# A change to a kernel

A Trainium2 kernel in raw Bass for eight cores. Each change is traced through the code before it is run; then its result is given, and at the end why.

## The inputs

From the reference program:

~~~python
kernel_name = 'mk_conv_preact_d2_conv_nchw512_ab1c07'
_drawn_inputs = setup_inputs
def setup_inputs(seed: int = 0):
    np.random.seed(seed)
    _w = jnp.asarray
    def _rec_inputs():
        import jax
        import jax.numpy as jnp
        _gk = jax.random.key(seed)
        x = -0.0002928 + 1 * jax.random.normal(jax.random.fold_in(_gk, 1), (8, 512, 32, 32), jnp.float32)
        return x
    x = _rec_inputs()
    def _L0_conv_setup():
        import jax, jax.numpy as jnp
        import numpy as np
        DIM = 512
        NUM_HEADS = 8
        KEY_DIM = 64
        VALUE_DIM = 64
        key = jax.random.key(seed)
        k1, k2, k3, k4, k5 = jax.random.split(key, 5)
        s = DIM ** (-0.5)
        x = jax.random.normal(k1, (8, DIM, 32, 32), dtype=jnp.float32)
        query_proj = jax.random.normal(k2, (NUM_HEADS, KEY_DIM, DIM), dtype=jnp.float32) * s
        key_proj = jax.random.normal(k3, (DIM, KEY_DIM), dtype=jnp.float32) * s
        value_proj = jax.random.normal(k4, (DIM, VALUE_DIM), dtype=jnp.float32) * s
        out_proj = jax.random.normal(k5, (DIM, NUM_HEADS, VALUE_DIM), dtype=jnp.float32) * s
        return {'x': x, 'query_proj': query_proj, 'key_proj': key_proj, 'value_proj': value_proj, 'out_proj': out_proj}
    _L0_conv_all = _L0_conv_setup()
    _L0_conv_in = {k: v for k, v in _L0_conv_all.items() if k in ('query_proj', 'key_proj', 'value_proj', 'out_proj', )}
    del _L0_conv_all
    def _L1_conv_setup():
        import jax, jax.numpy as jnp
        import numpy as np
        key = jax.random.key(seed)
        k1, k2, k3, k4, k5 = jax.random.split(key, 5)
        B, Cin, H, W = (64, 512, 28, 28)
        Cout, Rout, Rin, KH, KW = (512, 128, 128, 3, 3)
        scale = 0.05
        return {'x': jax.random.normal(k1, (B, Cin, H, W), dtype=jnp.float32), 'first_factor': jax.random.normal(k2, (Rin, Cin), dtype=jnp.float32) * scale, 'core_tensor': jax.random.normal(k3, (Rout, Rin, KH, KW), dtype=jnp.float32) * scale, 'last_factor': jax.random.normal(k4, (Cout, Rout), dtype=jnp.float32) * scale, 'bias': jax.random.normal(k5, (Cout,), dtype=jnp.float32) * scale}
    _L1_conv_all = _L1_conv_setup()
    _L1_conv_in = {k: v for k, v in _L1_conv_all.items() if k in ('first_factor', 'core_tensor', 'last_factor', 'bias', )}
    del _L1_conv_all
    return {
        "x": x,
        "L0_conv_query_proj": _L0_conv_in["query_proj"],
        "L0_conv_key_proj": _L0_conv_in["key_proj"],
        "L0_conv_value_proj": _L0_conv_in["value_proj"],
        "L0_conv_out_proj": _L0_conv_in["out_proj"],
        "L1_conv_first_factor": _L1_conv_in["first_factor"],
        "L1_conv_core_tensor": _L1_conv_in["core_tensor"],
        "L1_conv_last_factor": _L1_conv_in["last_factor"],
        "L1_conv_bias": _L1_conv_in["bias"],
    }
def setup_inputs(seed=0):
    import zlib
    import numpy as np
    out = dict(_drawn_inputs(seed))
    spreads = {}
    factors = {}
    for name, (base, spread) in spreads.items():
        noise = np.random.default_rng([zlib.crc32(name.encode()), seed]).standard_normal(out[name].shape)
        drawn = base * np.exp(spread * noise) if base else spread * noise
        out[name] = jnp.asarray(drawn.astype(out[name].dtype))
    for name, factor in factors.items():
        out[name] = (out[name] * factor).astype(out[name].dtype)
    return out
~~~

## The kernel

This version passes the check below. Parts that the changes do not touch are left out, as marked.

~~~python
from contextlib import ExitStack
import concourse.bass as bass
from concourse import mybir
F32 = mybir.dt.float32
F32R = mybir.dt.float32r
ALU = mybir.AluOpType
ACT = mybir.ActivationFunctionType
AX = mybir.AxisListType
P = 128
HALF = 512
EPS = 1e-5
def build_program(nc, x, kvq_w, query_w, out_w, first_w, core_w, last_w, bias_w, out):
    _, C, HGT, WID = x.shape
    N = HGT * WID
    CT = C // P
    PAIRS = 1 + query_w.shape[1]
# ... lines 17 to 19 left out
    HALVES = N // HALF
# ... lines 21 to 23 left out
    UNITS = PAIRS * HALVES
    SUBS = 2 * UNITS
    MT = N // P
    STEPS = MT // 2
# ... lines 28 to 30 left out
    PARTS = 2 * HALVES
# ... lines 32 to 40 left out
    VAR_AT, GVAR_AT = {(13, 3): 0, (14, 3): 1}, {(13, 3): 0, (14, 3): 1}
    FACTOR_HIGH_AT, PIXELS_HIGH_AT = {(14, 3): 0, (15, 1): 1}, {(14, 3): [(0, 0)], (15, 0): [(0, 1), (1, 0)], (15, 1): [(1, 1)]}
# ... lines 43 to 49 stand in the diff
    LAST_WITHIN = {(1, 5): 0, (1, 8): 1, (2, 5): 4, (2, 8): 5}
    LAST_AFTER = [(), (2, 3), range(6, RESULTS)]
    ADDED_BY_POOL = (6, 7)
# ... lines 53 to 59 stand in the diff
        def sb(name, shape, dt=F32):
            return ctx.enter_context(nc.sbuf_tensor(name, shape, dt))
        def sem(name):
            return ctx.enter_context(nc.semaphore(name))
        x1 = sb("x1", [P, CT, N])
        xh, xl = sb("xh", [P, CT, N], F32R), sb("xl", [P, CT, N], F32R)
# ... lines 66 to 70 left out
        pf = sb("pf", [P, 2, N])
# ... lines 72 to 76 left out
        kvqh, kvql = sb("kvqh", [P, CT, 2 * P], F32R), sb("kvql", [P, CT, 2 * P], F32R)
        wqh, wql = sb("wqh", [P, PAIRS - 1, CT, P], F32R), sb("wql", [P, PAIRS - 1, CT, P], F32R)
        w1h, w1l = sb("w1h", [P, CT, P], F32R), sb("w1l", [P, CT, P], F32R)
        w2h, w2l = sb("w2h", [P, TAPS, P], F32R), sb("w2l", [P, TAPS, P], F32R)
        w3h, w3l = sb("w3h", [P, C], F32R), sb("w3l", [P, C], F32R)
# ... lines 82 to 96 stand in the diff
        v_full, q_full = rbc[:, 0, :].rearrange("p (m n) -> p m n", n=KD), rbc[:, 1, :]
        kv_full = osum[:].rearrange("p a b -> p (a b)")
        centred = osum[:, 0, :]
        last_kept = [pf[:, 0, 0:HALF // 2], pf[:, 0, HALF // 2:HALF]]
# ... lines 101 to 107 left out
        st = ctx.enter_context(nc.psum_tensor("st", [P, 2, 2, HALF], F32))
        ob = ctx.enter_context(nc.psum_tensor("ob", [P, 2, HALF], F32))
        ring = ctx.enter_context(nc.psum_tensor("ring", [P, 2, HALF], F32))
        st_bank = [st[:, 0, 0, :], st[:, 0, 1, :], st[:, 1, 0, :], st[:, 1, 1, :]]
        kv_bank = st_bank[0:2]
        v_bank = ob[:, 0, :].rearrange("p (m n) -> p m n", n=KD)
        first_max_bank = [st_bank[2], st_bank[3], ob[:, 0, :]]
        sums_bank = ob[:, 0, :].rearrange("p (t n) -> p t n", t=QT)
        rec_bank = [ob[0:KD, 0, :], ob[0:KD, 1, :]]
# ... lines 117 to 123 stand in the diff
        class Norm:
            def __init__(self, name, batches):
                self.batches = [slice(*b) for b in batches]
                self.stats = sb(name + "_stats", [P, CT, PARTS, 3])
                self.dmean, self.spread = (sb(name + n, [P, CT, PARTS]) for n in ("_dm", "_sp"))
                self.neg_mean, self.vsum, self.rstd = (sb(name + n, [P, CT]) for n in ("_gm", "_vs", "_rs"))
                self.stat_done = sem(name + "_stat_done")
                self.mean_made = sem(name + "_mean_made")
                self.mean_kept = sem(name + "_mean_kept")
                self.dev_done = sem(name + "_dev_done")
                self.spread_done = sem(name + "_spread_done")
                self.var_made = sem(name + "_var_made")
                self.vsum_done = sem(name + "_vsum_done")
                self.rstd_done = sem(name + "_rstd_done")
                self.high_done = sem(name + "_high_done")
                self.low_dve = sem(name + "_low_dve")
                self.centred_done = sem(name + "_centred_done")
                self.low_pool = sem(name + "_low_pool")
                self.w_hi = sem(name + "_w_hi")
# ... lines 143 to 151 stand in the diff
        kv_made, k_hi, k_lo, kb_done, kv_kept = (sem(n) for n in ("kv_made", "k_hi", "k_lo", "kb_done", "kv_kept"))
        v_turned, v_hi, v_lo = sem("v_turned"), sem("v_hi"), sem("v_lo")
        ring_made, max_read = sem("ring_made"), sem("max_read")
        k_lo_pool = sem("k_lo_pool")
# ... lines 156 to 161 left out
        low_dve, low_pool = sem("low_dve"), sem("low_pool")
# ... lines 163 to 167 left out
        o_norm, o_hi, o_lo = sem("o_norm"), sem("o_hi"), sem("o_lo")
# ... lines 169 to 175 left out
        def ahead_tiles(s, k):
            if s == 0 and k < 2:
                return [(1, n) for n in ((2, 3, 4), (5, 6))[k]]
            if k == 3:
                return [(s + 2, n) for n in (0, 1) if s + 2 < SUBS]
            return [(s + 1, n) for n in ((2, 3), (4, 5, 6), (7,))[k] if s + 1 < SUBS]
# ... lines 182 to 190 stand in the diff
        for s in range(SUBS + 1):
            for k in range(STEPS):
                ring_items += [("max",) + item for item in ahead_tiles(s, k)]
                for kind, at in (("queries", QUERIES_AT), ("project", PROJECT_AT), ("partial", PARTIAL_AT),
# ... lines 195 to 199 left out
        for item in head:
            if item[0] == "max":
                counted.append(item)
            elif item[0] == "tile" and item[2] == CT - 1:
# ... lines 204 to 209 stand in the diff
            if item == ("queries", 2):
                return ob[:, 1, :]
            return ring[:, place[item] % 2, :]
        def query_weights(pair):
            if pair == 0:
# ... lines 215 to 221 stand in the diff
                pe.matmul(bank, wh, ah, start=(first and n == 0), stop=False)
                pe.matmul(bank, wl, ah, start=False, stop=False)
                last = pe.matmul(bank, wh, al, start=False, stop=(final and n == len(hi_lo_pairs) - 1))
# ... lines 225 to 244 left out
        def half(j):
            return slice(j * HALF, (j + 1) * HALF)
# ... lines 247 to 257 left out
        @block.sync
        def _(sp):
# ... lines 260 to 272 stand in the diff
                row = sub_queries(qb, slice(KD, KD + 1), s).bitcast(F32)
                if s < BROKEN:
                    sp.dma_start(row, nmax[:, s % 2, :].bitcast(F32)).then_inc(max_row, 16)
                else:
                    for a in range(2):
                        sp.dma_start(row[:, a, :], nmax[:, s % 2, 2 * a:2 * a + 2].bitcast(F32)).then_inc(max_row, 16)
            def spread_queries_high(u):
                sp.wait_ge(q_hi, u)
                for a in range(2):
                    src = qs[a * 64:a * 64 + 64, u % 2, 0, :].bitcast(F32)
                    sp.dma_start(qa[0:64, u % 2, a, :].bitcast(F32), src).then_inc(q_spread[a], 16)
                    sp.dma_start(qa[64:128, u % 2, a, :].bitcast(F32), src).then_inc(q_spread[a], 16)
            def spread_queries_low(u):
                sp.wait_ge(q_lo, u)
                for a in range(2):
                    sp.dma_start(qb[0:64, u % 2, a, :].bitcast(F32), qs[a * 64:a * 64 + 64, u % 2, 1, :].bitcast(F32)
                                 ).then_inc(ql_spread, 16)
            max_to_row(0)
# ... lines 291 to 299 stand in the diff
                    spread_queries_low(2)
                if (s - 1, 3) in QUERIES_AT:
# ... lines 302 to 305 left out
                if 1 <= s <= BROKEN:
                    r = (s - 1) % 2
                    sp.wait_ge(o_kept, s)
                    sp.dma_start(sumt[:, r, :], osum[64:65, r, :]).then_inc(sums_turned, 16)
                    sp.wait_ge(rec_done, s)
                    sp.dma_start(bounce[r:r + 1, :].rearrange("o (p c) -> (o p) c", c=QT), rect[:, r, :]
                                 ).then_inc(rec_stored, 16)
                    sp.wait_ge(rec_stored, s * 16)
                    if s == 1:
                        sp.wait_ge(v_lo, 1)
# ... lines 316 to 326 left out
        def _(pool):
# ... lines 328 to 347 left out
            def inverse_deviation(norm, b):
                t = norm.batches[b]
                pool.wait_ge(norm.vsum_done, b + 1)
                pool.tensor_tensor(norm.rstd[:, t], norm.vsum[:, t], neg_half[:, t], ALU.pow
                                   ).then_inc(norm.rstd_done, 1)
            def centre(norm, c, dst):
                pool.wait_ge(norm.mean_kept, norm.batch_of(c) + 1)
                if c > 0:
                    pool.wait_ge(norm.low_pool, c)
                pool.tensor_scalar(dst, x1[:, c, half(1)], norm.neg_mean[:, c:c + 1], 1.0, ALU.add, ALU.mult
                                   ).then_inc(norm.centred_done, 1)
            def centred_low(norm, c, src):
                pool.wait_ge(norm.centred_done, c + 1)
# ... lines 361 to 366 stand in the diff
                                   ALU.add, ALU.mult).then_inc(n2.centred_done, 1)
            def split(dst_hi, dst_lo, src, hi_done, lo_done, n):
                pool.tensor_scalar(dst_hi, src, 1.0, 0.0, ALU.mult, ALU.add).then_inc(hi_done, 1)
                pool.wait_ge(hi_done, n)
                pool.tensor_tensor(dst_lo, src, dst_hi.bitcast(F32), ALU.subtract).then_inc(lo_done, 1)
            def normalise(t):
                rows = slice((t % 2) * 64, (t % 2) * 64 + 64)
                pool.wait_ge(low_pool, (t + 2) * STEPS + 2)
# ... lines 375 to 377 left out
                if t % 2 == 0 and t >= 2:
                    pool.wait_ge(o_hi, t // 2)
                    pool.wait_ge(o_lo, t // 2)
# ... lines 381 to 400 stand in the diff
            pool.wait_ge(v_hi, 1)
            pool.wait_ge(v_kept, 1)
            pool.tensor_tensor(v2[:, :, 0:KD], v_full, v1[:, :, 0:KD].bitcast(F32), ALU.subtract).then_inc(v_lo, 1)
            for g in range(G):
                step = (g // STEPS, g % STEPS)
# ... lines 406 to 409 left out
                cols = slice(HALF, 2 * HALF)
                pool.tensor_tensor(pl[:, g % 2, cols], pf[:, g % 2, cols],
                                   ph[:, g % 2, cols].bitcast(F32), ALU.subtract).then_inc(low_pool, 1)
# ... lines 413 to 415 left out
                if step in CORE_WEIGHTS_AT:
                    n = CORE_WEIGHTS_AT[step]
# ... lines 418 to 426 stand in the diff
                    normalise(step[0] - 2)
                if step in GVAR_AT:
                    inverse_deviation(n2, GVAR_AT[step])
# ... lines 430 to 447 left out
        def _(act):
            def hi(dst, src, s):
                act.activation(dst, src, ACT.Copy).then_inc(s, 1)
            def centred_high(norm, c, halves=range(HALVES)):
                act.wait_ge(norm.mean_kept, norm.batch_of(c) + 1)
                for j in halves:
                    act.activation(xh[:, c, half(j)], x1[:, c, half(j)], ACT.Identity,
                                   bias=norm.neg_mean[:, c:c + 1]).then_inc(norm.high_done, 1)
            def scaled_high(norm, c, dst, src):
                act.activation(dst, src, ACT.Copy, scale=norm.rstd[:, c:c + 1]).then_inc(norm.w_hi, 1)
            def queries_high(u):
                item = ("queries", u)
                act.wait_ge(ring_made, made[item])
# ... lines 461 to 463 left out
                        act.wait_ge(q_spread[a], (u - 2) * 32)
                hi(tokens(qs[:, u % 2, 0, :]), pixels(ring_bank(item)), q_hi)
# ... lines 466 to 489 stand in the diff
                act.wait_ge(kv_made, j + 1)
# ... lines 491 to 496 stand in the diff
                hi(kb[0:KD, half(j)], kv_bank[j][0:KD, :], kb_done)
            for rows in (slice(0, KD), slice(KD, P)):
                first_queries_high(1, rows)
            queries_high(1)
            act.wait_ge(n1.w_lo, CT)
# ... lines 502 to 511 left out
            for s in range(SUBS):
                for k in range(STEPS):
                    g = s * STEPS + k
# ... lines 515 to 522 stand in the diff
                    scores = st[:, g % 2, :, :].rearrange("p a b -> p (a b)")
                    act.activation(pf[:, g % 2, :], scores, ACT.Exp).then_inc(exp_full, 1)
# ... lines 525 to 530 stand in the diff
                        u = (s - 2) // 2
                        act.wait_ge(o_norm, 2 * (u + 1))
                        hi(unit_slot(oth, u), onorm[:], o_hi)
                    if (s, k) in FACTOR_HIGH_AT:
                        c = FACTOR_HIGH_AT[s, k]
                        act.wait_ge(first_loaded, 16)
                        act.wait_ge(n2.rstd_done, c + 1)
# ... lines 538 to 545 left out
            for c in range(2, CT):
                centred_high(n2, c)
                act.wait_ge(n2.rstd_done, c + 1)
# ... lines 549 to 559 left out
            for i, n in enumerate(ADDED_BY_POOL):
                _, c, _, bank = result(n)
                act.wait_ge(last_made, n + 1)
                act.activation(last_kept[i], bank, ACT.Identity, bias=bias_col[:, c:c + 1]).then_inc(last_copied, 1)
            act.wait_ge(last_pool, len(ADDED_BY_POOL))
            store(act, ADDED_BY_POOL[0], len(ADDED_BY_POOL))
        @block.tensor
        def _(pe):
# ... lines 568 to 586 stand in the diff
                    if item[2] >= 3:
# ... lines 588 to 603 left out
                elif kind == "mean":
                    pe.wait_ge(n2.mean_kept, rest[0] + 1)
                else:
                    pe.wait_ge(n2.vsum_done, rest[0] + 1)
            def queries_tile(u, c):
                pair, j = unit_at(u)
                mm = three_pass(pe, ring_bank(("queries", u)),
                                [(*(w[:, c, :] for w in query_weights(pair)), xh[:, c, half(j)], xl[:, c, half(j)])],
                                c == 0, c == CT - 1)
                if c == CT - 1:
# ... lines 614 to 619 stand in the diff
                mm = three_pass(pe, kv_bank[j], [(kvqh[:, c, 0:P], kvql[:, c, 0:P], xh[:, c, half(j)], xl[:, c, half(j)])],
                                c == 0, c == CT - 1)
                if c == CT - 1:
                    mm.then_inc(kv_made, 1)
            def max_scores(s, n):
# ... lines 625 to 635 left out
                pe.matmul(ring_bank(item), max_queries(s, t),
                          ka[:, half(j)], start=True, stop=True).then_inc(ring_made, 1)
            def scores(g, i):
# ... lines 639 to 643 left out
                bank = st[:, g % 2, i, :]
# ... lines 645 to 655 left out
            def outputs(g, i):
                s, m = g // STEPS, 2 * (g % STEPS) + i
                bank, cols = ob[:, s % 2, :], half(i)
# ... lines 659 to 674 left out
            def first_factor_tile(c):
                pe.wait_ge(n2.w_hi, c + 1)
                for halves in ((0, 1),) if c < CT - 1 else ((0,), (1,)):
                    for j in halves:
                        pe.wait_ge(n2.high_done, 2 * c + j + 1)
                        pe.matmul(y_bank[j], w1h[:, c, :], xh[:, c, half(j)], start=(c == 0), stop=False)
                        if j == 0:
                            pe.wait_ge(n2.w_lo, c + 1)
                        pe.matmul(y_bank[j], w1l[:, c, :], xh[:, c, half(j)], start=False, stop=False)
                    for j in halves:
                        if j == 1 and c < CT - 1:
                            pe.wait_ge(n2.low_pool, c + 1)
                        else:
                            pe.wait_ge(n2.low_dve, c + j + 1)
# ... lines 689 to 691 left out
            def warm_up(times, bank):
# ... lines 693 to 729 stand in the diff
                    if (s, n) == (0, 0):
                        pe.wait_ge(k_lo, 1)
                    if (s, n) == (0, QT):
                        pe.wait_ge(k_lo_pool, 1)
# ... lines 734 to 756 left out
            for g in range(G + LAG):
# ... lines 758 to 778 left out
                if (s, k) in QUERIES_AT:
                    queries(QUERIES_AT[s, k])
# ... lines 781 to 787 stand in the diff
                    n = PARTIAL_AT[s, k]
                    ring_bank_free(("partial", n))
                    pe.wait_ge(o_lo, PAIRS + 2)
# ... lines 791 to 795 left out
                if (s, k) == (SUBS, 0):
                    pe.wait_ge(o_lo, PAIRS + 3)
# ... lines 798 to 832 left out
            def last_factor(n):
                p, c, _, bank = result(n)
# ... lines 835 to 853 left out
            for p, (start, length) in enumerate(PIECES):
                bank = z_bank[p][:, 0:length]
# ... lines 856 to 870 left out
        def _(dve):
            def lo(dst, full, high, s):
                return dve.tensor_tensor(dst, full, high.bitcast(F32), ALU.subtract).then_inc(s, 1)
            def statistics(norm, n):
                c, j = n // HALVES, n % HALVES
                dve.bn_stats(norm.stats[:, c, 2 * j:2 * j + 2, :].rearrange("p a b -> p (a b)"),
                             x1[:, c, half(j)]).then_inc(norm.stat_done, 1)
            def mean_and_spread(norm, b, bank):
# ... lines 879 to 886 stand in the diff
                                  ALU.add).then_inc(norm.dev_done, 1)
                dve.wait_ge(norm.dev_done, b + 1)
                dve.scalar_tensor_tensor(norm.spread[:, t, :], norm.dmean[:, t, :], float(N // PARTS),
                                         norm.dmean[:, t, :], ALU.mult, ALU.mult).then_inc(norm.spread_done, 1)
            def variance(norm, b, bank):
# ... lines 892 to 898 stand in the diff
                dve.scalar_tensor_tensor(xl[:, c, half(j)], x1[:, c, half(j)], norm.neg_mean[:, c:c + 1],
                                         xh[:, c, half(j)].bitcast(F32), ALU.add, ALU.subtract
                                         ).then_inc(norm.low_dve, 1)
            def scaled_low(norm, c, dst, src, high):
                dve.wait_ge(norm.rstd_done, norm.batch_of(c) + 1)
                dve.wait_ge(norm.w_hi, c + 1)
                dve.scalar_tensor_tensor(dst, src, norm.rstd[:, c:c + 1], high.bitcast(F32), ALU.mult, ALU.subtract
                                         ).then_inc(norm.w_lo, 1)
            def first_weights_low(c):
                scaled_low(n1, c, kvql[:, c, :], kvq_raw[:, c, :], kvqh[:, c, :])
# ... lines 909 to 941 left out
            def half_statistics(c, j):
                dve.wait_ge(x_loaded[c], 16)
                statistics(n1, HALVES * c + j)
            def tile_statistics(c):
# ... lines 946 to 971 stand in the diff
            lo(ka[KD:P, half(0)], kv_bank[0][0:KD, :], ka[0:KD, half(0)], k_lo)
# ... lines 973 to 999 left out
            for s in range(SUBS + 1):
                for k in range(STEPS):
# ... lines 1002 to 1017 left out
                    if (s, k) == (0, 1):
# ... lines 1019 to 1025 stand in the diff
                                          ).then_inc(o_lo, 1)
                    if (s, k) == (SUBS - 1, 2):
# ... lines 1028 to 1031 left out
                    if (s, k) in PROJECT_AT:
                        n = PROJECT_AT[s, k]
                        c, cols = piece(n)
                        dve.wait_ge(ring_made, made["project", n])
# ... lines 1036 to 1047 left out
            def add_attention(n):
                c, cols = piece(n)
# ... lines 1050 to 1081 left out
            for n in ADDED_BY_DVE:
                p, c, tile, bank = result(n)
# ... lines 1084 to 1099 left out
    core = np.asarray(L1_conv_core_tensor)
# ... lines 1101 to 1119 left out
~~~

## The check

Each version is built for the chip and then run in the instruction-level simulator with its race detector on. The run must end, and the outputs must be finite and agree with the reference within bounds. A version can fail by a data race, a semaphore race, a deadlock, NaN or inf, wrong values, a read of memory that it has not written, or a refusal by the build. The simulator fills memory that was never written with NaN and refuses most reads of bytes that still belong to an earlier tile. The race detector takes semaphore waits and drains, with what follows from them, as order. Queue order serves between TensorE's matmuls and transposes, except in the row-tile case below; on another engine it does not order a compute instruction's write after an earlier compute instruction's read, whatever the distance. It also counts as data races, when nothing orders them, two engines on one PSUM bank and 32-partition quadrant, reads included; two matmuls from different row tiles of one tiling mode into one bank and quadrant; and two Pool instructions in which different Q7 cores both read or both write the same 16 partitions, the cores being counted from each operand's start partition. A wait on an engine's compute instruction covers its earlier compute instructions. Most reads of SBUF or PSUM bytes last written under another tensor's name are refused, padding included.

## Change 1, to the kernel above

~~~diff
--- before.py
+++ after.py
@@ -43,7 +43,10 @@
     FINISHED_LOW_AT = {(15, 0): 0, (15, 1): 1}
     CENTRE_AT, CENTRED_LOW_AT = {(14, 3): 0, (15, 1): 1}, {(15, 0): 0, (15, 2): 1}
     OUT_WEIGHTS_AT = {(2 * p + 6, 0): p for p in range(PAIRS)}
-    CORE_WEIGHTS_AT = {(0, 3): 0, (1, 1): 1, (1, 3): 2}
+    CORE_WEIGHTS_AT = {(2, 3): 0, (3, 0): 1, (3, 3): 2}
+    QUERY_WEIGHTS_SCALED_AT, QUERY_WEIGHTS_HIGH_AT, QUERY_WEIGHTS_LOW_AT = (
+        {(0, 2): 1, (1, 0): 2}, {(0, 3): 1, (1, 1): 2}, {(0, 3): 1, (1, 2): 2})
+    UNIT_ORDER = [(0, 0), (0, 1)] + [(p, 0) for p in range(1, PAIRS)] + [(p, 1) for p in range(1, PAIRS)]
     LAST_WEIGHTS_AT = (0, 1)
     PIECES = [(0, HALF), (HALF, HALF // 2), (HALF + HALF // 2, HALF // 2)]
     RESULTS = len(PIECES) * CT
@@ -53,7 +56,7 @@
     STORED_BY_SYNC = [(0, 1), (1, 1), (2, 1), (3, 1), (4, 2), (8, 2), (10, 2)]
     Z_LOW_AFTER = {1: 1, 5: 2}
     ADDED_BY_DVE = [n for n in range(RESULTS) if n not in ADDED_BY_POOL]
-    WARM_BEFORE_MEAN, WARM_BEFORE_VARIANCE, WARM_BEFORE_PRODUCTS = (12, 4), 4, 2
+    WARM_FIRST, WARM_BESIDE_NORM = 12, (2, 3, 2, 2, 2)
     WARM_BEFORE_FIRST_FACTOR = 2
     ctx = ExitStack()
     with ctx:
@@ -82,15 +85,14 @@
         wo_raw = sb("wo_raw", [P, PAIRS, C])
         core_raw = sb("core_raw", [P, TAPS, P])
         ident = sb("ident", [P, P])
-        neg_avg, avg_var = sb("neg_avg", [P, P]), sb("avg_var", [P, P])
+        neg_avg, avg_var, avg_all = sb("neg_avg", [P, P]), sb("avg_var", [P, P]), sb("avg_all", [P, P])
         eps_part = sb("eps_part", [P, 2 * PARTS])
         bias_col = sb("bias_col", [P, CT])
         neg_half = sb("neg_half", [P, CT])
         nmax2 = sb("nmax2", [P, QT, 2])
         nmax = sb("nmax", [P, 2, QT], F32R)
         sumt, rect = sb("sumt", [P, 2, QT]), sb("rect", [P, 2, QT])
-        wq_raw = pf[:].rearrange("p a b -> p (a b)")[:, 0:(PAIRS - 1) * C].rearrange(
-            "p (q t n) -> p q t n", q=PAIRS - 1, t=CT)
+        wq_raw = wo_raw[:, 0:PAIRS - 1, :].rearrange("p q (t n) -> p q t n", t=CT)
         kvq_raw = rbc[:].rearrange("p a b -> p (a b)").rearrange("p (t n) -> p t n", t=CT)
         last_raw = onorm[:]
         first_raw = core_raw[:, CT:2 * CT, :]
@@ -117,7 +119,7 @@
         y_bank, z_bank = [ob[:, 0, :], ob[:, 1, :]], [*st_bank[0:2], ring[:, 0, :]]
         last_bank = [st_bank[2], st_bank[3], ob[:, 0, :], ob[:, 1, :]]
         x_loaded = [sem(f"x{c}_loaded") for c in range(CT)]
-        kvq_loaded, wq_loaded = sem("kvq_loaded"), sem("wq_loaded")
+        kvq_loaded, wq_loaded = [sem(f"kvq{h}_loaded") for h in range(2)], sem("wq_loaded")
         last_loaded, core_loaded = sem("last_loaded"), sem("core_loaded")
         first_loaded, wo_loaded, bias_loaded = sem("first_loaded"), sem("wo_loaded"), sem("bias_loaded")
         ones_ready, consts_ready = sem("ones_ready"), sem("consts_ready")
@@ -143,9 +145,9 @@
                 self.w_lo = sem(name + "_w_lo")
             def batch_of(self, c):
                 return next(b for b, t in enumerate(self.batches) if t.start <= c < t.stop)
-        n1, n2 = Norm("n1", [(0, 2), (2, 4)]), Norm("n2", [(0, 1), (1, 2), (2, 3), (3, 4)])
+        n1, n2 = Norm("n1", [(0, 1), (1, 2), (2, 3), (3, 4)]), Norm("n2", [(0, 1), (1, 2), (2, 3), (3, 4)])
         avg_ready = sem("avg_ready")
-        wq_hi, wq_lo = sem("wq_hi"), sem("wq_lo")
+        wq_scaled, wq_hi, wq_lo = sem("wq_scaled"), sem("wq_hi"), sem("wq_lo")
         wo_hi, wo_lo = sem("wo_hi"), sem("wo_lo")
         core_hi, core_lo = sem("core_hi"), sem("core_lo")
         last_hi, last_lo = sem("last_hi"), sem("last_lo")
@@ -182,9 +184,9 @@
         def ahead_early(s, k):
             return not (k == 3 and s % 2 == 0)
         FIRST_MAXIMA = 2 * QT
-        head = [("tile", 1, 0)] + [("max", 0, n) for n in range(3)] + [("tile", 1, 1), ("max", 0, 3), ("tile", 1, 2)]
-        head += [("max", 0, 4), ("max", 0, 5), ("tile", 1, 3), ("max", 0, 6), ("tile", 2, 0), ("max", 0, 7)]
-        head += [("turn values",)] + [("tile", 2, c) for c in range(1, CT)] + [("max", 1, 0), ("max", 1, 1)]
+        head = [("tile", 1, c) for c in range(CT - 1)] + [("max", 0, n) for n in range(3)] + [("tile", 1, CT - 1)]
+        head += [("max", 0, n) for n in range(3, 6)] + [("tile", 2, 0), ("max", 0, 6), ("max", 0, 7), ("tile", 2, 1)]
+        head += [("turn values",), ("tile", 2, 2), ("tile", 2, 3), ("max", 1, 0), ("max", 1, 1)]
         def max_tile(s, n):
             return (n % QT, n // QT) if s == 0 else (n // 2, n % 2)
         ring_items = [("queries", 0), ("queries", 1), ("max", 1, 0), ("max", 1, 1)]
@@ -204,6 +206,9 @@
                 counted.append(("queries", item[1]))
         counted += [item for item in ring_items[4:] if item[0] in ("queries", "max", "project")]
         made = {item: n + 1 for n, item in enumerate(counted)}
+        def norm_columns(norm, b, bank):
+            first = b * PARTS if norm is n1 else 0
+            return bank[:, first:first + PARTS]
         def ring_bank(item):
             if item[:2] == ("max", 0):
                 return first_max_bank[item[2] % 3]
@@ -215,7 +220,7 @@
                 return kvqh[:, :, P:2 * P], kvql[:, :, P:2 * P]
             return wqh[:, pair - 1], wql[:, pair - 1]
         def unit_at(u):
-            return u % PAIRS, u // PAIRS
+            return UNIT_ORDER[u]
         def three_pass(pe, bank, hi_lo_pairs, first=True, final=True):
             last = None
             for n, (wh, wl, ah, al) in enumerate(hi_lo_pairs):
@@ -260,13 +265,18 @@
             def load_x(c):
                 sp.dma_start(x1[:, c, :].rearrange("p (o n) -> p o n", o=1),
                              x[0:1, c * P:(c + 1) * P].rearrange("o p h w -> p o (h w)")).then_inc(x_loaded[c], 16)
-            for c in range(CT):
-                load_x(c)
-            sp.dma_start(kvq_raw, kvq_w).then_inc(kvq_loaded, 16)
+            def load_weights(h):
+                sp.dma_start(kvq_raw[:, 2 * h:2 * h + 2, :],
+                             kvq_w[:, 2 * h:2 * h + 2, :]).then_inc(kvq_loaded[h], 16)
+            load_x(0)
+            load_x(1)
+            load_weights(0)
+            load_x(2)
+            load_x(3)
+            load_weights(1)
             sp.dma_start(wq_raw, query_w).then_inc(wq_loaded, 16)
             sp.dma_start(last_raw, last_w).then_inc(last_loaded, 16)
             sp.dma_start(core_raw[:].rearrange("p t n -> p (t n)"), core_w).then_inc(core_loaded, 16)
-            sp.dma_start(wo_raw[:], out_w).then_inc(wo_loaded, 16)
             sp.dma_start(bias_col[:], bias_w).then_inc(bias_loaded, 16)
             def max_to_row(s):
                 sp.wait_ge(max_done, s + 1)
@@ -291,9 +301,12 @@
             spread_queries_high(1)
             spread_queries_low(1)
             for s in range(SUBS + 1):
-                if s == 4:
+                if s == 6:
                     sp.wait_ge(core_lo, len(CORE_WEIGHTS_AT))
                     sp.dma_start(first_raw, first_w).then_inc(first_loaded, 16)
+                if s == 4:
+                    sp.wait_ge(wq_lo, PAIRS - 1)
+                    sp.dma_start(wo_raw[:], out_w).then_inc(wo_loaded, 16)
                 if s == 2:
                     sp.wait_ge(st_made, 2 * STEPS)
                     spread_queries_high(2)
@@ -361,6 +374,12 @@
                 pool.wait_ge(norm.high_done, 2 * c + 2)
                 pool.tensor_tensor(xl[:, c, half(1)], src, xh[:, c, half(1)].bitcast(F32), ALU.subtract
                                    ).then_inc(norm.low_pool, 1)
+            def query_weights_scaled(q):
+                pool.tensor_tensor(wq_raw[:, q], wq_raw[:, q], n1.rstd[:].rearrange("p (t n) -> p t n", n=1).to_broadcast(
+                    [P, CT, P]), ALU.mult).then_inc(wq_scaled, 1)
+            def query_weights_low(q):
+                pool.wait_ge(wq_hi, q + 1)
+                pool.tensor_tensor(wql[:, q], wq_raw[:, q], wqh[:, q].bitcast(F32), ALU.subtract).then_inc(wq_lo, 1)
             def centre_late(c):
                 pool.wait_ge(n2.mean_kept, c + 1)
                 pool.tensor_scalar(late_centred[:, c, :], x1[:, c, half(1)], n2.neg_mean[:, c:c + 1], 1.0,
@@ -381,20 +400,23 @@
                 pool.tensor_tensor(onorm[rows, :], osum[0:64, t % 2, :], rbc[0:64, t % 2, :], ALU.mult
                                    ).then_inc(o_norm, 1)
                 pool.wait_ge(o_norm, t + 1)
-            centre(n1, 0, centred)
-            inverse_deviation(n1, 0)
-            centred_low(n1, 0, centred)
-            centre(n1, 1, centred)
-            centred_low(n1, 1, centred)
-            inverse_deviation(n1, 1)
-            centre(n1, 2, centred)
-            centred_low(n1, 2, centred)
-            centre(n1, 3, centred)
-            centred_low(n1, 3, centred)
+            for c in range(CT - 1):
+                centre(n1, c, centred)
+                inverse_deviation(n1, c)
+                centred_low(n1, c, centred)
+            inverse_deviation(n1, CT - 1)
+            centre(n1, CT - 1, centred)
+            centred_low(n1, CT - 1, centred)
+            pool.wait_ge(wq_loaded, 16)
+            pool.wait_ge(n1.rstd_done, CT)
+            query_weights_scaled(0)
+            pool.wait_ge(wq_scaled, 1)
             pool.wait_ge(k_hi, 2)
             pool.wait_ge(kv_kept, 1)
             pool.tensor_tensor(ka[KD:P, half(1)], kv_full[0:KD, half(1)], ka[0:KD, half(1)].bitcast(F32),
                                ALU.subtract).then_inc(k_lo_pool, 1)
+            pool.wait_ge(k_lo_pool, 1)
+            query_weights_low(0)
             pool.wait_ge(q_hi, 1)
             pool.wait_ge(q_kept, 1)
             pool.tensor_tensor(qs[:, 1, 1, :], q_full, qs[:, 1, 0, :].bitcast(F32), ALU.subtract).then_inc(q_lo, 1)
@@ -418,9 +440,13 @@
                     pool.wait_ge(core_loaded, 16)
                     split(w2h[:, 3 * n:3 * n + 3], w2l[:, 3 * n:3 * n + 3], core_raw[:, 3 * n:3 * n + 3],
                           core_hi, core_lo, n + 1)
+                if step in QUERY_WEIGHTS_SCALED_AT:
+                    query_weights_scaled(QUERY_WEIGHTS_SCALED_AT[step])
+                if step in QUERY_WEIGHTS_LOW_AT:
+                    query_weights_low(QUERY_WEIGHTS_LOW_AT[step])
                 if step in OUT_WEIGHTS_AT:
                     p = OUT_WEIGHTS_AT[step]
-                    pool.wait_ge(ring_made, made["queries", PAIRS + p])
+                    pool.wait_ge(ring_made, made["queries", UNIT_ORDER.index((p, 1))])
                     pool.wait_ge(wo_loaded, 16)
                     split(*query_weights(p), wo_raw[:, p, :].rearrange("p (t n) -> p t n", t=CT), wo_hi, wo_lo, p + 1)
                 if step[1] == 1 and step[0] >= 2:
@@ -466,24 +492,30 @@
             def first_queries_high(a, rows):
                 hi(tokens(qa[rows, 0, a, :]), pixels(ring_bank(("queries", 0))[a * 64:a * 64 + 64]), q0_hi)
             def first_weights_high(c):
-                act.wait_ge(kvq_loaded, 16)
+                act.wait_ge(kvq_loaded[c // 2], 16)
                 act.wait_ge(n1.rstd_done, n1.batch_of(c) + 1)
                 scaled_high(n1, c, kvqh[:, c, :], kvq_raw[:, c, :])
             act.wait_ge(consts_ready, 3)
             act.activation(avg_var[:], neg_avg[:], ACT.Copy, scale=-float(PARTS) / N).then_inc(avg_ready, 1)
+            act.activation(avg_all[:], neg_avg[:], ACT.Copy, scale=-1.0).then_inc(avg_ready, 1)
+            def spread(norm, c):
+                act.wait_ge(norm.mean_kept, c + 1)
+                act.activation(norm.spread[:, c, :], norm.stats[:, c, :, 1], ACT.Square, bias=norm.neg_mean[:, c:c + 1]
+                               ).then_inc(norm.spread_done, 1)
+            def query_weights_high(q):
+                act.wait_ge(wq_scaled, q + 1)
+                hi(wqh[:, q], wq_raw[:, q], wq_hi)
+            spread(n1, 0)
             centred_high(n1, 0)
-            centred_high(n1, 1, (0,))
-            first_weights_high(0)
-            centred_high(n1, 1, (1,))
-            first_weights_high(1)
-            centred_high(n1, 2)
-            centred_high(n1, 3)
-            first_weights_high(2)
-            first_weights_high(3)
-            act.wait_ge(wq_loaded, 16)
-            for c in range(CT):
-                act.activation(wqh[:, :, c, :], wq_raw[:, :, c, :], ACT.Copy, scale=n1.rstd[:, c:c + 1]
-                               ).then_inc(wq_hi, 1)
+            for c in range(1, CT):
+                spread(n1, c)
+                if c < CT - 1:
+                    first_weights_high(c - 1)
+                centred_high(n1, c, (0,))
+                if c == CT - 1:
+                    first_weights_high(c - 1)
+                centred_high(n1, c, (1,))
+            first_weights_high(CT - 1)
             act.wait_ge(ring_made, made["queries", 0])
             first_queries_high(0, slice(0, KD))
             for j in range(HALVES):
@@ -491,6 +523,7 @@
                 hi(ka[0:KD, half(j)], kv_bank[j][0:KD, :], k_hi)
             act.wait_ge(n1.low_pool, CT)
             hi(kv_full[:, half(1)], kv_bank[1], kv_kept)
+            query_weights_high(0)
             act.wait_ge(k_lo, 1)
             hi(kv_full[:, half(0)], kv_bank[0], kv_kept)
             for j in range(HALVES):
@@ -515,8 +548,6 @@
                     if k == 2 and s >= 1:
                         keep_outputs(s - 1)
                     act.wait_ge(st_made, g + 1)
-                    if g == 0:
-                        act.wait_ge(wq_lo, CT)
                     if g >= 2:
                         act.wait_ge(low_dve, g - 1)
                         act.wait_ge(low_pool, g - 1)
@@ -525,6 +556,8 @@
                     if g >= 2:
                         act.wait_ge(av_made, g - 1)
                     act.activation(ph[:, g % 2, :], scores, ACT.Exp).then_inc(exp_hi, 1)
+                    if (s, k) in QUERY_WEIGHTS_HIGH_AT:
+                        query_weights_high(QUERY_WEIGHTS_HIGH_AT[s, k])
                     if (s, k) in QUERIES_AT:
                         queries_high(QUERIES_AT[s, k])
                     if (s >= 3 and s % 2 == 1 and k == 3 and s < SUBS - 1) or (s, k) == (SUBS - 1, 2):
@@ -568,19 +601,19 @@
             def group_mean(norm, b, bank):
                 t = norm.batches[b]
                 pe.wait_ge(norm.stat_done, t.stop * HALVES)
-                pe.matmul(bank[:, 0:(t.stop - t.start) * PARTS], neg_avg[:], norm.stats[:, t, :, 1], start=True, stop=True
+                pe.matmul(norm_columns(norm, b, bank), neg_avg[:], norm.stats[:, t, :, 1], start=True, stop=True
                           ).then_inc(norm.mean_made, 1)
             def variance_within(norm, b, bank):
                 t = norm.batches[b]
-                cols = bank[:, 0:(t.stop - t.start) * PARTS]
+                cols = norm_columns(norm, b, bank)
                 pe.wait_ge(norm.stat_done, t.stop * HALVES)
                 pe.matmul(cols, avg_var[:], eps_part[:, 0:(t.stop - t.start) * PARTS], start=True, stop=False)
                 pe.matmul(cols, avg_var[:], norm.stats[:, t, :, 2], start=False, stop=False)
             def group_variance(norm, b, bank):
                 t = norm.batches[b]
-                cols = bank[:, 0:(t.stop - t.start) * PARTS]
+                cols = norm_columns(norm, b, bank)
                 pe.wait_ge(norm.spread_done, b + 1)
-                pe.matmul(cols, avg_var[:], norm.spread[:, t, :].rearrange("p c q -> p (c q)"), start=False, stop=True
+                pe.matmul(cols, (avg_all if norm is n1 else avg_var)[:], norm.spread[:, t, :].rearrange("p c q -> p (c q)"), start=False, stop=True
                           ).then_inc(norm.var_made, 1)
             def ring_bank_free(item):
                 if item[:2] == ("max", 0):
@@ -614,6 +647,8 @@
                     mm.then_inc(ring_made, 1)
             def queries(u):
                 ring_bank_free(("queries", u))
+                if u - 2 < PAIRS - 1:
+                    pe.wait_ge(wq_lo, u - 1)
                 for c in range(CT):
                     queries_tile(u, c)
             def keys_values_tile(j, c):
@@ -693,37 +728,78 @@
                 for _ in range(times):
                     pe.matmul(bank, v1[:, 0, :], v1[:, 0:HALF // P, :].rearrange("p m n -> p (m n)"),
                               start=True, stop=True)
+            def high_products(c):
+                pe.wait_ge(n1.w_hi, c + 1)
+                pe.wait_ge(n1.high_done, 2 * c + 1)
+                pe.matmul(kv_bank[0], kvqh[:, c, 0:P], xh[:, c, half(0)], start=(c == 0), stop=False)
+                pe.matmul(q0_bank, kvqh[:, c, P:2 * P], xh[:, c, half(0)], start=(c == 0), stop=False)
+                pe.wait_ge(n1.high_done, 2 * c + 2)
+                pe.matmul(kv_bank[1], kvqh[:, c, 0:P], xh[:, c, half(1)], start=(c == 0), stop=False)
+            def low_weight_products(c):
+                pe.wait_ge(n1.w_lo, c + 1)
+                pe.matmul(kv_bank[0], kvql[:, c, 0:P], xh[:, c, half(0)], start=False, stop=False)
+                pe.matmul(q0_bank, kvql[:, c, P:2 * P], xh[:, c, half(0)], start=False, stop=False)
+                pe.matmul(kv_bank[1], kvql[:, c, 0:P], xh[:, c, half(1)], start=False, stop=False)
+            def low_pixel_products(c):
+                pe.wait_ge(n1.low_dve, c + 1)
+                pe.matmul(kv_bank[0], kvqh[:, c, 0:P], xl[:, c, half(0)], start=False, stop=False)
+                pe.matmul(q0_bank, kvqh[:, c, P:2 * P], xl[:, c, half(0)], start=False, stop=False)
+                pe.wait_ge(n1.low_pool, c + 1)
+                pe.matmul(kv_bank[1], kvqh[:, c, 0:P], xl[:, c, half(1)], start=False, stop=False)
+            def last_tile_products(c):
+                pe.wait_ge(n1.high_done, 2 * c + 2)
+                pe.wait_ge(n1.low_dve, c + 1)
+                pe.wait_ge(n1.w_hi, c + 1)
+                pe.matmul(q0_bank, kvqh[:, c, P:2 * P], xh[:, c, half(0)], start=False, stop=False)
+                pe.matmul(kv_bank[0], kvqh[:, c, 0:P], xh[:, c, half(0)], start=False, stop=False)
+                pe.matmul(q0_bank, kvqh[:, c, P:2 * P], xl[:, c, half(0)], start=False, stop=False)
+                pe.matmul(kv_bank[0], kvqh[:, c, 0:P], xl[:, c, half(0)], start=False, stop=False)
+                pe.matmul(kv_bank[1], kvqh[:, c, 0:P], xh[:, c, half(1)], start=False, stop=False)
+                pe.wait_ge(n1.w_lo, c + 1)
+                pe.matmul(q0_bank, kvql[:, c, P:2 * P], xh[:, c, half(0)], start=False, stop=True).then_inc(ring_made, 1)
+                pe.matmul(kv_bank[0], kvql[:, c, 0:P], xh[:, c, half(0)], start=False, stop=True).then_inc(kv_made, 1)
+                pe.matmul(kv_bank[1], kvql[:, c, 0:P], xh[:, c, half(1)], start=False, stop=False)
+                pe.wait_ge(n1.low_pool, c + 1)
+                pe.matmul(kv_bank[1], kvqh[:, c, 0:P], xl[:, c, half(1)], start=False, stop=True).then_inc(kv_made, 1)
+            def first_mean(c):
+                group_mean(n1, c, ob[:, 0, :])
+                variance_within(n1, c, ob[:, 1, :])
+            def first_variance(c):
+                group_variance(n1, c, ob[:, 1, :])
+            q0_bank = ring_bank(("queries", 0))
             pe.wait_ge(ones_ready, 1)
-            warm_up(WARM_BEFORE_MEAN[0], st_bank[3])
+            warm_up(WARM_FIRST, st_bank[3])
             pe.wait_ge(consts_ready, 9)
-            pe.wait_ge(avg_ready, 1)
-            group_mean(n1, 0, ob[:, 0, :])
-            variance_within(n1, 0, ob[:, 1, :])
-            warm_up(WARM_BEFORE_VARIANCE, st_bank[3])
-            group_variance(n1, 0, ob[:, 1, :])
-            warm_up(WARM_BEFORE_MEAN[1], st_bank[3])
-            pe.wait_ge(n1.mean_kept, 1)
-            group_mean(n1, 1, ob[:, 0, :])
-            pe.wait_ge(n1.vsum_done, 1)
-            variance_within(n1, 1, ob[:, 1, :])
-            warm_up(WARM_BEFORE_PRODUCTS, st_bank[3])
-            for c in range(CT):
-                pe.wait_ge(n1.w_lo, c + 1)
-                pe.wait_ge(n1.low_dve, c + 1)
-                if c == CT - 1:
-                    queries_tile(0, c)
-                keys_values_tile(0, c)
-                if c == 0:
-                    group_variance(n1, 1, ob[:, 1, :])
-                if c < CT - 1:
-                    queries_tile(0, c)
-                pe.wait_ge(n1.low_pool, c + 1)
-                keys_values_tile(1, c)
+            pe.wait_ge(avg_ready, 2)
+            first_mean(0)
+            warm_up(WARM_BESIDE_NORM[0], st_bank[3])
+            first_variance(0)
+            warm_up(WARM_BESIDE_NORM[1], st_bank[3])
+            pe.wait_ge(n1.stat_done, 3)
+            warm_up(WARM_BESIDE_NORM[2], st_bank[3])
+            first_mean(1)
+            warm_up(WARM_BESIDE_NORM[3], st_bank[3])
+            first_variance(1)
+            warm_up(WARM_BESIDE_NORM[4], st_bank[3])
+            high_products(0)
+            low_pixel_products(0)
+            first_mean(2)
+            low_weight_products(0)
+            high_products(1)
+            first_variance(2)
+            first_mean(3)
+            low_pixel_products(1)
+            low_weight_products(1)
+            first_variance(3)
+            high_products(2)
+            low_pixel_products(2)
+            low_weight_products(2)
+            last_tile_products(3)
             for kind, *item in head:
                 if kind == "tile":
                     u, c = item
-                    if u == 1:
-                        pe.wait_ge(wq_lo, c + 1)
+                    if u == 2 and c == 0:
+                        pe.wait_ge(wq_lo, 1)
                     queries_tile(u, c)
                 elif kind == "max":
                     s, n = item
@@ -781,7 +857,7 @@
                 if (s, k) in PROJECT_AT:
                     n = PROJECT_AT[s, k]
                     ring_bank_free(("project", n))
-                    pe.wait_ge(o_lo, PAIRS)
+                    pe.wait_ge(o_lo, PAIRS + 1)
                     pe.wait_ge(wo_lo, PAIRS)
                     project_out(n, ring_bank(("project", n)), range(PAIRS)).then_inc(ring_made, 1)
                 if (s, k) in PARTIAL_AT:
@@ -879,8 +955,10 @@
                 t = norm.batches[b]
                 n = t.stop - t.start
                 dve.wait_ge(norm.mean_made, b + 1)
-                dve.tensor_reduce(norm.neg_mean[:, t], bank[:, 0:n * PARTS].rearrange("p (c q) -> p c q", q=PARTS),
+                dve.tensor_reduce(norm.neg_mean[:, t], norm_columns(norm, b, bank).rearrange("p (c q) -> p c q", q=PARTS),
                                   AX.X, ALU.add).then_inc(norm.mean_kept, 1)
+                if norm is n1:
+                    return
                 dve.wait_ge(norm.mean_kept, b + 1)
                 dve.tensor_tensor(norm.dmean[:, t, :], norm.stats[:, t, :, 1],
                                   norm.neg_mean[:, t].rearrange("p (c q) -> p c q", q=1).to_broadcast([P, n, PARTS]),
@@ -892,7 +970,7 @@
                 t = norm.batches[b]
                 dve.wait_ge(norm.var_made, b + 1)
                 dve.tensor_reduce(norm.vsum[:, t],
-                                  bank[:, 0:(t.stop - t.start) * PARTS].rearrange("p (c q) -> p c q", q=PARTS),
+                                  norm_columns(norm, b, bank).rearrange("p (c q) -> p c q", q=PARTS),
                                   AX.X, ALU.add).then_inc(norm.vsum_done, 1)
             def centred_low(norm, c, j=0):
                 dve.wait_ge(norm.high_done, 2 * c + j + 1)
@@ -946,26 +1024,28 @@
                 for j in range(HALVES):
                     half_statistics(c, j)
             tile_statistics(0)
-            tile_statistics(1)
-            tile_statistics(2)
             mean_and_spread(n1, 0, ob[:, 0, :])
+            half_statistics(1, 0)
+            variance(n1, 0, ob[:, 1, :])
+            half_statistics(1, 1)
+            centred_low(n1, 0)
+            mean_and_spread(n1, 1, ob[:, 0, :])
+            half_statistics(2, 0)
+            variance(n1, 1, ob[:, 1, :])
+            half_statistics(2, 1)
+            first_weights_low(0)
+            mean_and_spread(n1, 2, ob[:, 0, :])
             half_statistics(3, 0)
-            variance(n1, 0, ob[:, 1, :])
+            variance(n1, 2, ob[:, 1, :])
             half_statistics(3, 1)
-            centred_low(n1, 0)
-            first_weights_low(0)
-            mean_and_spread(n1, 1, ob[:, 0, :])
             centred_low(n1, 1)
-            variance(n1, 1, ob[:, 1, :])
+            mean_and_spread(n1, 3, ob[:, 0, :])
             first_weights_low(1)
+            variance(n1, 3, ob[:, 1, :])
             centred_low(n1, 2)
+            first_weights_low(2)
             centred_low(n1, 3)
-            first_weights_low(2)
             first_weights_low(3)
-            for c in range(CT):
-                dve.wait_ge(wq_hi, c + 1)
-                dve.scalar_tensor_tensor(wql[:, :, c, :], wq_raw[:, :, c, :], n1.rstd[:, c:c + 1],
-                                         wqh[:, :, c, :].bitcast(F32), ALU.mult, ALU.subtract).then_inc(wq_lo, 1)
             dve.wait_ge(q0_hi, 1)
             dve.tensor_copy(qa[KD:P, 0, 0, :], qa[0:KD, 0, 0, :].bitcast(F32)).then_inc(q0_copied, 1)
             dve.wait_ge(k_hi, 1)
@@ -1019,7 +1099,7 @@
                         queries_low(2)
                     if (s, k) in QUERIES_AT:
                         queries_low(QUERIES_AT[s, k])
-                    if (k == 2 and s >= 4 and s % 2 == 0 and s < SUBS) or (s, k) == (SUBS - 1, 3):
+                    if (k == (1 if s == SUBS - 4 else 2) and s >= 4 and s % 2 == 0 and s < SUBS) or (s, k) == (SUBS - 1, 3):
                         u = (s - 4) // 2 if s < SUBS - 1 else UNITS - 2
                         dve.wait_ge(o_hi, u + 1)
                         dve.tensor_tensor(unit_slot(otl, u), onorm[:], unit_slot(oth, u).bitcast(F32), ALU.subtract
~~~

### Trace

1. Hunks in order.
 - Tables: `CORE_WEIGHTS_AT` later; three `QUERY_WEIGHTS_*_AT` tables; `UNIT_ORDER`; new warm-up counts.
 - Memory: `avg_all` added; `wq_raw` moves from `pf` to `wo_raw[:, 0:PAIRS-1]`.
 - Semaphores: `kvq_loaded` split in two, `wq_scaled` added; `n1` gets four batches.
 - `head` order, `norm_columns`, `unit_at`.
 - SP: load order, `first_w` at s=6, `out_w` at s=4.
 - Pool: query weights scaled in place and low part; new prologue; `OUT_WEIGHTS_AT` wait.
 - Act: `avg_all`, `spread` by Square, `wqh` copies; the g=0 `wq_lo` wait is removed.
 - PE: column choice, `avg_all`, split products, new prologue, `wq_lo` waits, project wait `PAIRS + 1`.
 - DVE: early return for n1, new order, `wq` block removed, one o_lo moved to k=1.

2. Sizes. Eight heads of 64 give PAIRS=4, so HALVES=2, UNITS=8, SUBS=16, PARTS=4, QT=4. `UNIT_ORDER` is (0,0),(0,1),(1,0),(2,0),(3,0),(1,1),(2,1),(3,1): eight distinct entries. `wq_raw` is [128,3,4,128] inside `wo_raw` [128,4,512], which fits. `avg_all` adds 512 bytes per partition; the total cannot be formed.

3. Is the variance the same number? Formerly spread was dmean² · 256 against avg_var = avg·4/1024, that is dmean²·avg. Now Act gives (mean_q + neg_mean)² and `avg_all` is `neg_avg` times -1.0, which is avg. They are equal. PE reads `avg_all` after `pe.wait_ge(avg_ready, 2)`. n2 keeps the DVE path and `avg_var`.

4. Does the early return drop an order on DVE? `mean_kept` was waited on by DVE itself, and `centred_low` reads `neg_mean` on DVE. It first waits `high_done` 2c+j+1, and Act's `centred_high` waits `mean_kept`. The order follows through Act.

5. Statistics banks `ob[:, 0]` and `ob[:, 1]`. Can PE write bank 0 for c=1 while DVE reads c=0? `first_variance(0)` waits `spread_done` 1, and Act's `spread` waits `mean_kept` 1, so the read has ended. Bank 1: `variance_within(1)` sits behind `stat_done` 4, made by `half_statistics(1, 1)`, which DVE issues after `variance(n1, 0)`. A wait on it covers the earlier read. For c=2 it is `stat_done` 6, after `variance(n1, 1)`; for c=3 it is 8, after `variance(n1, 2)`. Different columns alone would not have helped; these waits do.

6. Accumulation. PSUM per the Trainium skill (PSUM page): a starting matmul clears bits across the whole bank. Between `variance_within(c)` and `group_variance(c)` PE writes only st banks and ring bank 0. For c=2 it issues `low_weight_products(0)` and `high_products(1)`, in `st_bank[0..1]` and `q0_bank`. Warm-ups use `st_bank[3]`. The product groups start at c=0 only, and each of c=0..3 gets high·high, low·high, high·low in all three banks. `kv_made` rises for bank 0, then bank 1, as Act expects.

7. Cycle check of the prologue. DVE: stats 0, mean 0, stat(1,0), var 0, stat(1,1), low 0, mean 1, and so on. PE `first_mean(1)` needs stat 4, behind var 0, which PE has already produced. `low_pixel_products(0)` needs `low_dve` 1, issued before DVE's mean 1. `first_mean(2)` needs stat 6, behind var 1, produced earlier. `low_weight_products(0)` needs `w_lo` 1, before DVE's mean 2. `high_products(1)` needs `w_hi` 2; Act has spread 2 in front, needing `mean_kept` 3 from `first_mean(2)`, already issued. `first_mean(3)` needs stat 8, behind var 2, already issued. `low_pixel_products(1)` needs DVE's low 1, before mean 3. `first_variance(3)` needs spread 4, after mean 3. `high_products(2)` needs `w_hi` 3, where Act waits `rstd_done` 3; Pool makes it after `vsum_done` 3. `low_pixel_products(2)` follows var 3. No cycle.

8. Pool prologue. `centre(c)` waits `low_pool` c, so `centred` is not overwritten early. After `centred_low(3)` comes `query_weights_scaled(0)`, behind `wq_loaded` and `rstd_done` CT. Its operands are fp32 in SBUF from partition 0, with a broadcast `[P, CT, P]`. The `ka[KD:P]` subtraction writes partitions 64..127 from cores 0..3, while neighbours write them from cores 4..7. `pool.wait_ge(wq_scaled, 1)` before and `pool.wait_ge(k_lo_pool, 1)` after separate them.

9. Could head and this prologue block each other? Act issues `kv_kept` 1, then `query_weights_high(0)` on `wq_scaled` 1; Pool scales before waiting `kv_kept` 1. PE `("tile", 2, 0)` waits `wq_lo` 1, which depends on `k_hi` 2 and Act only. max(0,4) waits `k_lo_pool`, which comes earlier still.

10. Tile 1 now uses pair 0, half 1: `kvqh`, `kvql`, covered by `w_lo` 4, `low_pool` 4 and `high_done` 8 from `last_tile_products`. Tile 2 writes `ob[:, 1]`; DVE's last variance read precedes `rstd_done` 4 and `w_hi` 4. max(0,2) writes `ob[:, 0]`, freed by `mean_kept` 4 through spread 4.

11. Later weights. Pool scales q=1 at (0,2), Act copies at (0,3) after `exp_hi`, and Pool subtracts at (0,3) waiting `wq_hi` 2. Act's copy waited `wq_scaled` 2, so Pool's own read-after-write is ordered. Act at (0,3) needs `low_pool` 2, signalled before Pool's extras. q=2 at (1,0),(1,1),(1,2) goes alike. `queries(u)` waits `wq_lo` u-1: 2 for unit 3, 3 for unit 4. Unit 2 is in head with 1.

12. `out_w` overwrites `wq_raw` at s=4 after `wq_lo` 3, which covers Act's reads through `wq_hi` 3. The Pool consumer at (6,0) waits `wo_loaded`. `first_w` at s=6 waits `core_lo` 3 from (3,3). `pf` no longer holds weights, so the lost g=0 wait guarded nothing left. Normalise at (3,1) uses rows 64 and waits `low_pool` 14, later than the core split at (3,0).

13. Does the output weight split hit weights in use? Pair 0 waits unit 1, its last user; pairs 1..3 wait units 5..7, as `PAIRS + p` did. Projection of half 0 needs units 0,2,3,4, hence `o_lo` 5, which is `PAIRS + 1`. Partial at 6 has (0,1),(1,1); at 7 also (2,1).

14. Unit 4's `o_lo` moves to DVE (12,1). Act makes `o_hi` 5 at (11,3) after `o_norm` 10 from Pool (11,1). Pool at (12,1) waits `o_lo` 5 after its `low_pool` increment, so no loop. `PROJECT_AT` is unseen, yet `wo_lo` 4 already kept it past Pool (12,0). The bodies of `unit_slot` and `project_out` are unseen; the verdict does not guess at them.

15. `rbc` still holds `kvq_raw`; DVE reads it after `w_hi`, which rests on `kvq_loaded[c // 2]`. Act waits `n1.w_lo` CT before the left-out lines that follow it.

16. Weighing: no printed line fails. The riskiest access is the reuse of `ob[:, 1]` by the next variance, closed by `pe.wait_ge(norm.stat_done, t.stop * HALVES)` and DVE's order. What remains open is the slot mapping of the reordered units and where the first projection stands. The forecast is a pass.

Verdict before the run: it passes the check (chance of passing: 80 in 100).

### Result

The version passed the check.

## Why change 1 passed

A near version failed with a data race:

~~~text
RaceCondition: Serialization hazard (Pool instruction with Q7 core 4 writing SBUF partitions 64-79 then Pool instruction with Q7 core 0 writing SBUF partitions 64-79): the earlier instruction is Pool instruction #28 and engine Pool is only synchronized with Pool instructions through #27 when the current instruction issues; two Q7 cores both reading, or both writing, the same 16 SBUF partitions at the same time can corrupt data and hang the Pool engine (seen on trn2 hardware). Make the Pool engine wait for the earlier instruction's completion before it issues the current one.
Earlier instruction:
[cut]
~~~

From that version to this one:

~~~diff
--- before.py
+++ after.py
@@ -411,8 +411,10 @@
             pool.wait_ge(n1.rstd_done, CT)
             query_weights_scaled(0)
+            pool.wait_ge(wq_scaled, 1)
             pool.wait_ge(k_hi, 2)
             pool.wait_ge(kv_kept, 1)
             pool.tensor_tensor(ka[KD:P, half(1)], kv_full[0:KD, half(1)], ka[0:KD, half(1)].bitcast(F32),
                                ALU.subtract).then_inc(k_lo_pool, 1)
+            pool.wait_ge(k_lo_pool, 1)
             query_weights_low(0)
             pool.wait_ge(q_hi, 1)
~~~

The easiest place to break was the Pool prologue. `query_weights_scaled(0)` writes `wq_raw` from partition 0, so core 4 writes partitions 64-79. The next Pool instruction writes `ka[KD:P, half(1)]` from partition 64, so core 0 writes those partitions. The rule comes from the check and the message: two Q7 cores must not both write the same 16 partitions at once, and queue order does not separate them.

The near version's message names core 4, then core 0. By that, instruction #28 is likely `query_weights_scaled(0)`. Its `pool.wait_ge(kv_kept, 1)` did not help: Act signals it after `act.wait_ge(n1.low_pool, CT)`, which reaches back only to the last `centred_low`, likely #27, and Act signals it before `query_weights_high(0)`. In this version `pool.wait_ge(wq_scaled, 1)` makes #28 complete first.

The mirror pair follows: the `ka` subtraction, then `query_weights_low(0)`, which writes `wql` from partition 0. Its own `wq_hi` wait covers the scaling but not the subtraction, so `pool.wait_ge(k_lo_pool, 1)` is needed. Removing only that second wait is not run. The simulator pass settles nothing about the chip.

The trace in hindsight. The forecast was right. Step 8 decided it: it counted cores 0..3 against 4..7 on partitions 64..127 and named both added waits. Step 9 is false in "depends on `k_hi` 2 and Act only": before `wq_lo` 1 Pool also waits for the DMA count `wq_loaded` 16, and for its own `n1.rstd_done` CT, `wq_scaled` 1 and `k_lo_pool` 1; the finding of no cycle still holds. The other numbers recount correctly. Steps 13 and 14 rested on the left-out bodies of `unit_slot` and `project_out`, and step 14 on the unseen `PROJECT_AT`. The pass settles, for the simulator, the open doubts about slot mapping and the first projection.

To carry over. When a change puts a Pool instruction that starts at partition 0 next to one that starts at partition 64, count the Q7 cores from each operand's start and look on each side for a wait that covers the earlier instruction (on it or on a later Pool compute instruction) or an explicit drain; a wait relayed through another engine covers only what that engine waited for.
